# A change to a kernel

A Trainium2 kernel in raw Bass. Each change is traced through the code before it is run; then its result is given, and at the end why.

## The inputs

From the reference program:

~~~python
kernel_name = 'mk_adaln_ffn_d1_seqx_r4_1ecc4f'
~~~

The reference program's inputs, by name, type and shape:

~~~text
x: float32 [8, 256, 1024]
itok_B_2_6: int32 [8]
L0_cond_W_gate: float32 [2752, 1024]
L0_cond_W_up: float32 [2752, 1024]
L0_cond_W_down: float32 [1024, 2752]
L0_cond_A_gate: float32 [1, 16, 16, 1024]
L0_cond_B_gate: float32 [1, 16, 2752, 16]
L0_cond_A_up: float32 [1, 16, 16, 1024]
L0_cond_B_up: float32 [1, 16, 2752, 16]
L0_cond_A_down: float32 [1, 16, 16, 2752]
L0_cond_B_down: float32 [1, 16, 1024, 16]
L0_ffn_W_gate: float32 [1024, 8]
L0_ffn_b_gate: float32 [8]
L0_ffn_W_e: float32 [8, 1024, 1024]
L0_ffn_b_e: float32 [8, 1024]
~~~

## The kernel

This version passes the check below. Parts that the changes do not touch are left out, as marked.

~~~python
from contextlib import ExitStack
import concourse.bass as bass
from concourse import mybir
F32 = mybir.dt.float32
F32R = mybir.dt.float32r
BF16 = mybir.dt.bfloat16
I32 = mybir.dt.int32
U32 = mybir.dt.uint32
ALU = mybir.AluOpType
ACT = mybir.ActivationFunctionType
AX = mybir.AxisListType
T = 2048
H = 1024
F = 2752
NG = 2
# ... lines 16 to 26 left out
FIRST_M = [0, 5, 11, 16, 21, 27, 33]
REM_M = {1: 10, 4: 26, 5: 32, 6: 38}
REM = {1: (0, 0), 4: (0, 1), 5: (1, 0), 6: (1, 1)}
# ... lines 30 to 37 left out
    def add(self, key, fn, *args):
        self.jobs.append((key, len(self.jobs), fn, args))
# ... lines 40 to 43 left out
def pos(g, q, j):
    if g == 0:
        return 7 * q + j if q >= 2 else 4 + j
    if q == 0:
        return [0, 1, 4, 5, 6, 7, 8][j]
    if q == 1:
        return [2, 3, 9, 10, 11, 12, 13][j]
    return 7 * q + j
def when_at(g, q, j):
    return 7 + j if g == 0 and q == 1 else pos(g, q, j)
def early(us):
    return (us - 9.4) / 3.57 - 1
AT_POS = [{pos(g, q, j): (q, j) for q in range(1 - g, NP) for j in range(7)} for g in range(2)]
def op(g, n):
    return g * OPS + n
def op_m(g, m):
    return g * OPS + D0 + 2 * m
def stage_end(g, s):
    m = REM_M.get(s, FIRST_M[s] + 4)
    return op_m(g, m) + 2
# ... lines 64 to 79 left out
    out.sort(key=lambda p: p[0])
# ... lines 81 to 85 left out
def build(nc, xp, xn, wp, agu, bgu, bdn, itok, wgt, wgb, bg, we, be, cst_f, cst_i, ident_d, ut_d, out):
# ... lines 87 to 91 left out
    with ctx:
        def sb(name, shape, dt):
            return ctx.enter_context(nc.sbuf_tensor(name, shape, dt))
        def sem(name):
            return ctx.enter_context(nc.semaphore(name))
        R = sb("R", [128, 32768], F32R)
# ... lines 98 to 103 left out
        brw = sb("brw", [128, 1024], F32)
# ... lines 105 to 111 left out
        Lg = sb("Lg", [128, 16, 8], F32)
        mx = sb("mx", [128, 16, 8], F32)
        mi = sb("mi", [128, 16, 8], U32)
# ... lines 115 to 122 stand in the diff
        meta = sb("meta", [128, 136], I32)
        msk = sb("msk", [128, 16, 8], BF16)
        oh = sb("oh", [128, 2, 16, 8], BF16)
        posi = sb("posi", [128, 3, 32], U32)
        PS = ctx.enter_context(nc.psum_tensor("PS", [128, 8, 512], F32))
        def tile(i, n=1):
            return FT[:, i * 512:(i + n) * 512]
        S_T, E_T, SG_T, AT_T, SP_T, ST_T, JK_T = 0, 4, 7, 11, 15, 18, 19
        SET_C, SET_U, SET_E = SG_T, AT_T, SP_T
        def raw_a(j):
            return tile(2 * (j % 35 % 3), 2)
# ... lines 134 to 140 stand in the diff
        def act20(part, w):
            b = ACT_O + part * 1024 + w * 512
            return R[:, b:b + 512]
        def act21(w):
# ... lines 145 to 160 stand in the diff
        def slot2(n, part):
            b = (n % 6) * 1024
# ... lines 163 to 174 left out
        s_hi, s_lo, s_lp, s_pe = sem("s_hi"), sem("s_lo"), sem("s_lp"), sem("s_pe")
# ... lines 176 to 179 left out
        s_xh, s_xl = sem("s_xh"), sem("s_xl")
        s_cl, s_cp, s_cs = sem("s_cl"), sem("s_cp"), sem("s_cs")
        s_ec, s_c, s_si, s_mu = sem("s_ec"), sem("s_c"), sem("s_si"), sem("s_mu")
        s_u1, s_u = sem("s_u1"), sem("s_u")
        s_2h, s_2l = sem("s_2h"), sem("s_2l")
# ... lines 185 to 190 stand in the diff
        s_t1, s_t1h, s_t1l = sem("s_t1"), sem("s_t1h"), sem("s_t1l")
        s_t2, s_t2h, s_t2l = sem("s_t2"), sem("s_t2h"), sem("s_t2l")
        s_z, s_e0, s_ev = sem("s_z"), sem("s_e0"), sem("s_ev")
# ... lines 194 to 198 left out
        s_v = sem("s_v")
        s_p0 = sem("s_p0")
# ... lines 201 to 208 left out
        s_rk = sem("s_rk")
# ... lines 210 to 221 left out
        wt_d = nc.dram_tensor("wt_scratch", (4, 5, 128, 2, 512), F32).ap()
        ag_d = nc.dram_tensor("ag_scratch", (128, 4, 256), F32).ap()
        ad_d = nc.dram_tensor("ad_scratch", (NG, 128, 4, 352), F32).ap()
        xt_d = nc.dram_tensor("xt_scratch", (4, 2, 128, 2, 512), F32).ap()
# ... lines 226 to 232 left out
        cB = ci[:, 0:22]
        cD = ci[:, 22:24]
# ... lines 235 to 241 left out
        def pe_op(g, n):
            return g * OPS + n + 1
# ... lines 244 to 248 left out
        def c_of(g, q, k):
            return g * 85 + 4 * q + k + 1
        def st_all(g):
            return 16 * 70 * (g + 1)
        def x_at(g, o, h):
            return g * 16 + 2 * (XORD if g else X_FIRST).index(o) + h + 1
# ... lines 255 to 263 left out
        z_base = [0, 3, 7, 10, 13, 17, 21, 24]
        def wait_z(e, g, s, i):
# ... lines 266 to 278 stand in the diff
                return s_pe, pe_op(g, 149)
            return s_z, g * 28 + [7, 17, 21, 28][i - 22]
# ... lines 281 to 383 left out
        def store_first(e):
            e.wait_ge(s_ar, 64)
            for bi in range(4):
                e.dma_start(ad_d[0, :, bi, :], AG0[bi][:, 256:608]).then_inc(s_as, 16)
# ... lines 388 to 393 left out
        AS_FIRST, AS_HALF, AS_ALL = 64, 128, 192
# ... lines 395 to 400 stand in the diff
            e.wait_ge(s_st, st_all(g))
            e.dma_start(FT[:, SP_T * 512:SP_T * 512 + 1408], ad_d[g].rearrange("p b n -> p (b n)")).then_inc(s_dr, 16)
        def mix_load(e, r):
            if r == 0:
                e.wait_ge(s_xl, 16)
# ... lines 406 to 425 left out
        def store_y(e, g, s, t0, t1):
# ... lines 427 to 429 left out
            last = s_yst if g < NG - 1 or s < 6 else s_y2 if s == 6 else s_y1
# ... lines 431 to 511 left out
        for o, key in (("T2", op_m(0, 36) + 1.9), ("T3", op(1, 0) + 1.0), ("T4", op(1, 0) + 2.9)):
# ... lines 513 to 558 left out
        def ioa(ap):
            return bass.IndirectOffsetOnAxis(ap=ap, axis=0)
# ... lines 561 to 608 left out
        def gather_ag(e):
            e.wait_ge(s_idx, 1)
            for bi in range(4):
                e.indirect_dma_start(out=AG0[bi], out_offset=None, in_=agu,
                                     in_offset=ioa(idx_a[:, bi:bi + 1])).then_inc(s_ar, 16)
        def gather_row(e, r):
# ... lines 615 to 621 left out
            e.indirect_dma_start(out=row_buf(r), out_offset=None, in_=agu,
                                 in_offset=ioa(idx_a[:, r:r + 1])).then_inc(s_rr, 16)
        def gather_b(e, g, p, w):
            n = b_val(g, p, 0, w) - 1
            if n % 48 == 0:
                e.wait_ge(s_idx, 3)
                e.wait_ge(s_gl, 4 * (g + 1))
# ... lines 629 to 644 stand in the diff
            i = at["d", g, m]
            e.wait_ge(s_hi, g * (LO1 + 2 * NM) + LO1 + 2 * m + 2)
            n = op_m(g, m)
            e.tensor_tensor(slot2(n, 1), pair(raw_t(i)), slot2(n, 0), ALU.subtract).then_inc(s_lp, 1)
# ... lines 649 to 677 left out
        def gather_y(e, b):
            if b < 2:
                e.wait_ge(s_ee, 3)
# ... lines 681 to 686 stand in the diff
                                     in_offset=ioa(gidx[:, b:b + 1])).then_inc(s_ge[b], 16)
# ... lines 688 to 695 left out
            e.indirect_dma_start(out=ybuf[:, b % 3, :], out_offset=None, in_=y_d,
                                 in_offset=ioa(gidx[:, b:b + 1])).then_inc(s_gd[b % 3], 16)
# ... lines 698 to 809 left out
        def x_hi(e, g, o, h):
# ... lines 811 to 820 left out
            else:
                e.wait_ge(s_xp, (1 if o == "T3" else 3) + h)
            if g == 0 and o == "T3":
                e.wait_ge(s_pe, 2)
                e.wait_ge(s_t1, 2)
            if g == 0 and o == "T4":
                e.wait_ge(s_xl, x_at(0, "T3", 1))
            if g and o in XORD[4:]:
                e.wait_ge(s_z, 28)
# ... lines 830 to 835 stand in the diff
            e.activation(xc("B11", 0, k), X0[0][:, k * 512:k * 512 + 512], ACT.Copy).then_inc(s_xh if k % 2 else s_x1h, 1)
        def b11_lo(e, k):
            if k % 2:
                e.wait_ge(s_xh, x_at(0, "B11", k // 2))
            else:
                e.wait_ge(s_x1h, k // 2 + 1)
            e.tensor_tensor(xc("B11", 1, k), X0[0][:, k * 512:k * 512 + 512], xc("B11", 0, k),
                            ALU.subtract).then_inc(s_xl if k % 2 else s_x1l, 1)
# ... lines 844 to 859 left out
        def x0_t4(e, h):
# ... lines 861 to 877 left out
        def e_hi(e, k):
            i = at["e", 0, k]
            arrived(e, i)
            e.wait_ge(s_pe, pe_op(1, 149))
            e.activation(s_w_t(0, k, 0), raw_t(i), ACT.Copy).then_inc(s_xh, 1)
        def e_lo(e, k):
            i = at["e", 0, k]
            e.wait_ge(s_xh, 30 + k + 1)
            e.tensor_tensor(s_w_t(0, k, 1), raw_t(i), s_w_t(0, k, 0), ALU.subtract).then_inc(s_el, 1)
# ... lines 887 to 906 stand in the diff
            return FT[:, o:o + 352].rearrange("p (c m) -> p c m", m=16)
        def ad_diff(e, g):
            e.wait_ge(s_dr, 16 * (g + 1))
            for bi in (2, 3):
# ... lines 911 to 970 stand in the diff
            if g == 0 and q == 1 and k < 2:
# ... lines 972 to 993 stand in the diff
                e.wait_ge(s_xl, 30)
            if q == 1 and k == 0:
                if g:
                    e.wait_ge(s_yst, 16 * 4)
                else:
                    e.wait_ge(s_c, 4)
                    e.wait_ge(s_xl, 16)
                    e.wait_ge(s_xp, 4)
            if (q % 2 and q > 1 and k == 0) or (q == 20 and k == 2):
# ... lines 1003 to 1009 stand in the diff
            e.activation(tile(SG_T + k), tile(SG_T + k), ACT.Silu).then_inc(s_si, 1)
        def plain_silu(e, k):
            if k == 0:
                e.wait_ge(s_p0, 1)
                e.wait_ge(s_xp, 4)
                e.wait_ge(s_xl, x_at(0, "T2", 1))
            e.activation(tile(SG_T + k), PS[:, [0, 2, 1, 3][k], :], ACT.Silu).then_inc(s_c, 1)
# ... lines 1017 to 1141 left out
        def l_step1(e, k):
# ... lines 1143 to 1149 left out
            e.tensor_tensor_reduce(out=tile(JK_T), in0=tile(ST_T), in1=ytp[:, (k % 2) * 512:(k % 2) * 512 + 512],
                                   scale=1.0, scalar=0.0, op0=ALU.mult, op1=ALU.add,
# ... lines 1152 to 1175 left out
        def block0_lo(e):
            e.wait_ge(s_f0, 1)
            e.tensor_tensor(ring_t(0, 1)[:, 0:512], PS[:, 5, :], ring_t(0, 0)[:, 0:512], ALU.subtract).then_inc(s_tl0, 1)
            e.wait_ge(s_tc, 1)
# ... lines 1180 to 1190 stand in the diff
                    if n < 11:
                        act.add(early(W_HI[n]), w_hi, 0, n)
# ... lines 1193 to 1211 left out
            for o in XORD if g else X_FIRST[1:]:
                for h in range(2):
# ... lines 1214 to 1217 left out
                    else:
                        act.add(early(X_HI[o][h]), x_hi, g, o, h)
                        dve.add(early(X_LO[o][h]), x_lo, g, o, h)
# ... lines 1221 to 1235 stand in the diff
                        dve.add(key + 0.01 * t + 0.005, b_lo, g, p, t, w)
            for i in range(4):
                key = op_m(g, FIRST_M[[1, 4, 5, 6][i]]) + 2.2
                act.add(key, bd_hi, g, i)
                dve.add(key + 0.01, bd_lo, g, i)
# ... lines 1241 to 1247 stand in the diff
                dve.add(key + 0.01, t2_lo, g, w)
# ... lines 1249 to 1259 stand in the diff
                    if q % 2:
                        dve.add(due + 0.3, gated, g, q, k)
# ... lines 1262 to 1291 left out
        dve.add(stage_end(1, 6) + 1.22, choice, 3)
        for h in range(2):
# ... lines 1294 to 1300 stand in the diff
            act.add(keys[at["e", 0, k]], e_hi, k)
            dve.add(keys[at["e", 0, k]] + 0.1, e_lo, k)
        def blk0_hi(e):
            e.wait_ge(s_f, 1)
            e.activation(ring_t(0, 0)[:, 0:512], PS[:, 5, :], ACT.Copy).then_inc(s_f0, 1)
            e.wait_ge(s_tp, 1)
            e.activation(ring_t(0, 0)[:, 512:1024], PS[:, 6, :], ACT.Copy).then_inc(s_tc, 1)
# ... lines 1308 to 1392 left out
        def linker(e, n):
            n = [n]
            def link(ins):
                n[0] += 1
                ins.then_inc(s_v, 1)
                e.wait_ge(s_v, n[0])
            return link
# ... lines 1400 to 1404 left out
        def adapter_rows(e):
            link = linker(e, 0)
            e.wait_ge(s_c0, 32)
            link(e.tensor_copy(loraf[:, :], lorai[:, :]))
            e.scalar_tensor_tensor(out=idx_a[:, :], in0=loraf[:, :], scalar=128.0,
# ... lines 1410 to 1423 stand in the diff
        RKV = PS[:, 7, 0:136].rearrange("p (t e) -> p t e", e=8)
# ... lines 1425 to 1429 left out
        def rows_of(e, link, pm_a, pm_b, pm, lo, hi, done):
# ... lines 1431 to 1433 left out
            e.tensor_scalar(gidx[:, lo:hi], pm[:, 0:n], -1.0, 0.0, ALU.add, ALU.max).then_inc(done, 1)
            link(e.tensor_scalar(pm[:, n:2 * n], pm[:, 0:n], 0.0, dump, ALU.is_equal, ALU.mult))
            e.scalar_tensor_tensor(out=sidx[:, lo:hi], in0=pm[:, 0:n], scalar=-1.0, in1=pm[:, n:2 * n],
                                   op0=ALU.add, op1=ALU.add).then_inc(done, 1)
        def early_hots(e):
            link = linker(e, 2)
            e.wait_ge(s_yst, 16 * 6)
            e.wait_ge(s_lm, 192)
            e.wait_ge(s_rk, 1)
            link(e.tensor_scalar(short, RKV[:, ET, 0:1], -1.0, 256.0, ALU.mult, ALU.add))
# ... lines 1444 to 1456 left out
            link(e.tensor_tensor(e_ob[:, :, 1], e_ob[:, :, 1],
                                 tok1[:, 0:1].rearrange("p (t b) -> p t b", b=1).to_broadcast([128, ET, 2]), ALU.mult))
            e.tensor_tensor(e_or, io128.rearrange("p (o r) -> p o r", o=1).to_broadcast([128, ET, 128]),
                            posi[:, 2, 0:ET].rearrange("p (t o) -> p t o", o=1).to_broadcast([128, ET, 128]),
                            ALU.is_equal).then_inc(s_ee, 1)
        E_LINKS = 2 + 1 + 2 + 1 + 2 + 1
        def early_rows(e):
            e.wait_ge(s_ep, 1)
            rows_of(e, linker(e, E_LINKS), EP[:, 0:2], EP[:, 2:4], e_pm, 0, 2, s_ee)
        E2 = E_LINKS + 3
# ... lines 1467 to 1560 left out
        def _(e):
# ... lines 1562 to 1565 left out
            def main1(g, n, x, bank, start, stop=False):
                G = op(g, n)
                for k in range(4):
                    if (g, n) == (0, 0) and k % 2 == 0 and x == "B11":
                        e.wait_ge(s_x1l, k // 2 + 1)
                    elif (g, n) == (0, 0) and x == "B11":
                        e.wait_ge(s_xl, x_at(0, x, k // 2))
                    elif n < (9 if g else 11) and k % 2 == 0:
                        e.wait_ge(s_xl, x_at(g, x, k // 2))
                    ks = slice(k * 128, (k + 1) * 128)
                    m = mm3(PS[:, bank, :], slot(G, 0)[:, ks], slot(G, 1)[:, ks], xc(x, 0, k), xc(x, 1, k),
# ... lines 1577 to 1606 stand in the diff
                ec = ec_of(g, 4 * q)
                n = pos(g, q, j)
                e.wait_ge(s_lo, lo_of(g, n))
                if j == 0:
                    if q >= 2:
                        e.wait_ge(s_c, g * 85 + 4 * (q - 1))
                    elif g:
                        if q:
                            e.wait_ge(s_ev, 28 * g)
                        else:
                            e.wait_ge(s_ev, ev_of(g - 1, 5, 3))
# ... lines 1618 to 1625 stand in the diff
                    m = main1(g, n, "T1", bk + 2, True, True)
                elif j == 3:
                    e.wait_ge(s_ec, ec + 1)
                    m = main1(g, n, "T2", bk, False, True)
# ... lines 1630 to 1650 stand in the diff
                e.wait_ge(s_lo, lo_of(0, n))
                m = main1(0, n, x, bank_, i % 4 < 2)
                if i >= 4:
                    m.then_inc(s_pe, 1)
            def half_unit(g):
                e.wait_ge(s_c, g * 85 + 80)
                e.wait_ge(s_lo, lo_of(g, 147))
                main1(g, 147, "B11", 4, True, True).then_inc(s_u1, 1)
# ... lines 1659 to 1692 stand in the diff
                    if i == 0:
                        e.wait_ge(s_c, g * 85 + 84)
                elif s == 1:
# ... lines 1696 to 1698 left out
                    elif i == 1:
                        e.wait_ge(s_c, 85 * (g + 1))
# ... lines 1701 to 1711 left out
            def piece(g, s, kp):
# ... lines 1713 to 1737 left out
                m.then_inc(s_pe, 2)
            def rem(g, s, i):
                w = REM[s][0]
                G = op_m(g, REM_M[s])
                ts = slice(i * 128, (i + 1) * 128)
                o = PS[:, bank(s, i), :]
# ... lines 1744 to 1753 stand in the diff
                e.wait_ge(s_lp, g * NM + m_ + 1)
                e.wait_ge(s_2l, 4 * (g + 1))
                for i in range(4):
# ... lines 1757 to 1763 stand in the diff
                e.wait_ge(s_t2l, 2 * g + REM[s][0] + 1)
                e.wait_ge(s_bl, g * 48 + 44 + i + 1)
            def last2(g):
# ... lines 1767 to 1769 left out
                for i in range(4):
# ... lines 1771 to 1778 left out
                    if g and i == 2:
                        sum2(1)
                        turn2(3)
# ... lines 1782 to 1788 stand in the diff
                e.wait_ge(s_cb, 80)
# ... lines 1790 to 1794 left out
                src = tile((SET_U if h else SET_E) + i)
# ... lines 1796 to 1812 left out
            def ranks(lo, hi):
# ... lines 1814 to 1816 left out
                for t in range(lo, hi):
                    e.matmul(RK[:, t + 1:17, :], ut[:, 128:256],
                             msk[:, t:t + 1, :].to_broadcast([128, 16 - t, 8]), start=(t == 0), stop=False,
                             skip_group_check=True)
                e.matmul(RK[:, lo:hi, :], ut[:, 0:128], msk[:, lo:hi, :], start=False, stop=(hi == 16),
                         skip_group_check=True).then_inc(s_rk, 1)
# ... lines 1823 to 1829 left out
            def first_pairs(g):
                if g == 0:
                    for i in range(6):
                        plain(i)
                    lora1_in(0, 0)
# ... lines 1835 to 1848 stand in the diff
                product(g, 0, 1)
# ... lines 1850 to 2011 left out
    bgt, but, bdt = (A["L0_cond_B_" + n][0].transpose(0, 2, 1) for n in ("gate", "up", "down"))
    z = np.zeros((16, 16, 64), np.float32)
    bgt = np.concatenate([bgt, z], 2).reshape(16, 16, 22, 1, 128)
    but = np.concatenate([but[:, :, :2688], z, but[:, :, 2688:]], 2).reshape(16, 16, 22, 1, 128)
    bgu = np.concatenate([bgt, but], 3).reshape(16 * 16 * 22, 256)
    bdn = bdt.reshape(16 * 16 * 2, 512)
# ... lines 2018 to 2034 left out
~~~

## The check

Each version is built for the chip and then run in the instruction-level simulator with its race detector on. The run must end, and the outputs must be finite and agree with the reference within bounds. A version can fail by a data race, a semaphore race, a deadlock, NaN or inf, wrong values, a read of memory that it has not written, or a refusal by the build. The simulator fills memory that was never written with NaN and refuses most reads of bytes that still belong to an earlier tile.

## Change 1, to the kernel above

~~~diff
--- before.py
+++ after.py
@@ -115,8 +115,8 @@
         lorai = sb("lorai", [128, 8], I32)
         loraf = sb("loraf", [128, 8], F32)
         idx_a = sb("idx_a", [128, 8], U32)
-        idx_b = sb("idx_b", [128, 8, 11], U32)
-        idx_d = sb("idx_d", [128, 8, 2], U32)
+        idx_b = sb("idx_b", [128, 4, 11], U32)
+        idx_d = sb("idx_d", [128, 4, 2], U32)
         gidx = sb("gidx", [128, NB], U32)
         sidx = sb("sidx", [128, NB], U32)
         sidx2 = sb("sidx2", [128, 2, NB - 31], U32)
@@ -134,7 +134,8 @@
         def xc(o, part, k, n=1):
             b = XO[o] * 4096 + part * 2048 + k * 512
             return R[:, b:b + n * 512]
-        A_O, ACT_O, AD_O, TT_O, BT_O = 16384, 22528, 25600, 28672, 30720
+        A_O, ACT_O, AD_O, TT_O, BT_O = 16384, 22528, 25600, 30720, 31744
+        AG_O = [26624, 28672]
         def a_ring(j, part):
             b = A_O + (j % 35 % 3) * 2048 + part * 1024
             return R[:, b:b + 1024]
@@ -145,16 +146,25 @@
             b = ACT_O + 2048 + w * 512
             return R[:, b:b + 512]
         def ag_t(bi):
-            return R[:, TT_O + bi * 512:TT_O + (bi + 1) * 512].rearrange("p (q m) -> p q m", m=32)
+            b = AG_O[bi // 2] + (bi % 2) * 1024
+            return R[:, b:b + 1024].rearrange("p (q m) -> p q m", m=64)
+        def ag_w(bi, k):
+            b = AG_O[bi // 2] + (bi % 2) * 1024 + k * 128
+            return R[:, b:b + 128]
         def ad_t(bi):
-            return R[:, AD_O + bi * 704:AD_O + (bi + 1) * 704].rearrange("p (c m) -> p c m", m=32)
-        def ad_w(bi, c):
-            b = AD_O + (bi * 22 + c) * 32
-            return R[:, b:b + 32]
-        TT = R[0:96, TT_O:TT_O + 2048].rearrange("p (w q n) -> p w q n", w=2, q=2)
+            w, i = divmod(bi, 2)
+            return R[:, AD_O + w * 2816:AD_O + (w + 1) * 2816].rearrange("p (c i m) -> p c i m", i=2, m=64)[:, :, i, :]
+        def ad_w(w, c):
+            b = AD_O + (w * 22 + c) * 128
+            return R[:, b:b + 128]
+        def tt(t, c0, n):
+            b = TT_O + 512 * (1 - t) + c0
+            return R[:, b:b + n]
         def b_t(n):
-            b = BT_O + (n % 2) * 1024
-            return R[0:96, b:b + 1024]
+            b = BT_O + (n % 2) * 512
+            return R[:, b:b + 512]
+        def rows64(i):
+            return slice(64 * i, 64 * i + 64)
         def slot(n, part):
             b = (n % 6) * 1024 + part * 512
             return ring[:, b:b + 512]
@@ -185,6 +195,7 @@
         s_Sa, s_st = sem("s_Sa"), sem("s_st")
         s_c0, s_cb, s_init, s_idx = sem("s_c0"), sem("s_cb"), sem("s_init"), sem("s_idx")
         s_ar, s_ag, s_gh, s_gl = sem("s_ar"), sem("s_ag"), sem("s_gh"), sem("s_gl")
+        s_agd = sem("s_agd")
         s_rr, s_as = sem("s_rr"), sem("s_as")
         s_dr, s_dd, s_dh, s_dl = sem("s_dr"), sem("s_dd"), sem("s_dh"), sem("s_dl")
         s_br, s_bh, s_bl = sem("s_br"), sem("s_bh"), sem("s_bl")
@@ -266,13 +277,14 @@
             if s in (0, 2, 3, 6) and i == 3:
                 e.wait_ge(s_pe, pe_m(g, FIRST_M[s] + 4))
             else:
-                e.wait_ge(s_z, g * 28 + z_base[s] + i + 1)
+                n = [1, 3, 2, 4][i] if s in (1, 4, 5, 7) else i + 1
+                e.wait_ge(s_z, g * 28 + z_base[s] + n)
         def bank(s, i):
             return (4 * min(s, 6) + i) % 7
         def b_after(n):
             g, i = divmod(n, 26)
             if g == 0 and i == 0:
-                return s_pe, pe_op(0, pos(0, 1, 2))
+                return s_p0, 1
             if i < NP:
                 return s_pe, pe_op(g, pos(g, i, 6))
             if i == NP:
@@ -395,6 +407,7 @@
         def load_ag(e):
             e.wait_ge(s_as, AS_ALL)
             e.wait_ge(s_bl, 48)
+            e.wait_ge(s_c, 85)
             e.dma_start(brw[:, :], ag_d.rearrange("p b n -> p (b n)")).then_inc(s_ag, 16)
         def load_ad(e, g):
             e.wait_ge(s_as, AS_ALL)
@@ -629,16 +642,13 @@
                 e.wait_ge(s_as, AS_FIRST)
             else:
                 e.wait_ge(s_bl, n)
-            for j in range(2):
-                e.indirect_dma_start(out=brw[0:96, j * 512:(j + 1) * 512], out_offset=None,
-                                     in_=bgu.rearrange("(r a) n -> r (a n)", a=2),
-                                     in_offset=ioa(idx_b[0:96, 4 * g + 2 * w + j, p:p + 1])).then_inc(s_br, 16)
+            e.indirect_dma_start(out=brw[:, 0:512], out_offset=None, in_=bgu.rearrange("(r a) n -> r (a n)", a=2),
+                                 in_offset=ioa(idx_b[:, 2 * g + w, p:p + 1])).then_inc(s_br, 16)
         def gather_d(e, g, i):
             e.wait_ge(s_bl, g * 48 + 44 + i)
             w, h = divmod(i, 2)
-            for j in range(2):
-                e.indirect_dma_start(out=brw[0:96, j * 512:(j + 1) * 512], out_offset=None, in_=bdn,
-                                     in_offset=ioa(idx_d[0:96, 4 * g + 2 * w + j, h:h + 1])).then_inc(s_br, 16)
+            e.indirect_dma_start(out=brw[:, 0:512], out_offset=None, in_=bdn,
+                                 in_offset=ioa(idx_d[:, 2 * g + w, h:h + 1])).then_inc(s_br, 16)
         def b_val(g, p, t, w):
             return g * 48 + 4 * p + 2 * w + t + 1
         def d_lo(e, g, m):
@@ -681,6 +691,7 @@
                 e.wait_ge(s_yst, 16 * 6)
                 if b == 0:
                     e.wait_ge(s_bl, 48 * NG)
+                    e.wait_ge(s_c, 85 * NG)
                 else:
                     e.wait_ge(s_al, 68)
                 e.indirect_dma_start(out=early_y(b), out_offset=None, in_=y_d[0:128 * ET, :],
@@ -830,6 +841,8 @@
             e.activation(xc(o, 0, 2 * h, 2), x_src(g, o, h), ACT.Copy).then_inc(s_xh, 1)
         def x_lo(e, g, o, h):
             e.wait_ge(s_xh, x_at(g, o, h))
+            if o == "T4":
+                e.wait_ge(s_t1, 2 * g + 1)
             e.tensor_tensor(xc(o, 1, 2 * h, 2), x_src(g, o, h), xc(o, 0, 2 * h, 2), ALU.subtract).then_inc(s_xl, 1)
         def b11_hi(e, k):
             e.wait_ge(s_q[k // 2] if k % 2 else s_q0[k // 2], 16)
@@ -887,20 +900,25 @@
         def ag_raw(g, bi):
             v = brw[:, bi * 256:(bi + 1) * 256] if g else AG0[bi][:, 0:256]
             return v.rearrange("p (q m) -> p q m", m=16)
+        def ag_sum(e):
+            e.wait_ge(s_ag, 16)
+            v = brw[:, 512:1024].rearrange("p (b h m) -> p b h m", b=2, h=2)
+            e.tensor_tensor(v[:, :, 1, :], v[:, :, 1, :], v[:, :, 0, :], ALU.add).then_inc(s_agd, 1)
         def ag_hi(e, g):
             if g:
-                e.wait_ge(s_ag, 16)
+                e.wait_ge(s_agd, 1)
                 e.wait_ge(s_z, 28)
             else:
                 e.wait_ge(s_init, 1)
                 e.wait_ge(s_ba, 1)
                 e.wait_ge(s_ar, 64)
             for bi in range(4):
-                e.activation(ag_t(bi)[:, :, 0:16], ag_raw(g, bi), ACT.Copy).then_inc(s_gh, 1)
+                v = ag_raw(g, bi).rearrange("p q (o m) -> p q o m", o=1).to_broadcast([128, 16, 3, 16])
+                e.activation(ag_t(bi)[:, :, 0:48].rearrange("p q (o m) -> p q o m", o=3), v, ACT.Copy).then_inc(s_gh, 1)
         def ag_lo(e, g):
             for bi in range(4):
                 e.wait_ge(s_gh, 4 * g + bi + 1)
-                e.tensor_tensor(ag_t(bi)[:, :, 16:32], ag_raw(g, bi),
+                e.tensor_tensor(ag_t(bi)[:, :, 48:64], ag_raw(g, bi),
                                 ag_t(bi)[:, :, 0:16], ALU.subtract).then_inc(s_gl, 1)
         def ad_raw(bi):
             o = SP_T * 512 + bi * 352
@@ -911,60 +929,77 @@
                 o = SP_T * 512 + bi * 352
                 v = FT[:, o:o + 320].rearrange("p (a c m) -> p a c m", c=2, m=16)
                 e.tensor_tensor(v[:, :, 1, :], v[:, :, 1, :], v[:, :, 0, :], ALU.subtract).then_inc(s_dd, 1)
-        def ad_hi(e, g):
+        def ad_hi(e, g, w):
             e.wait_ge(s_dd, 2 * (g + 1))
-            e.wait_ge(s_pe, pe_op(g, 146))
-            for bi in range(4):
-                e.activation(ad_t(bi)[:, :, 0:16], ad_raw(bi), ACT.Copy).then_inc(s_dh, 1)
-        def ad_lo(e, g):
-            for bi in range(4):
+            e.wait_ge(s_pe, pe_op(g, 149 if w else 146))
+            for bi in (2 * w, 2 * w + 1):
+                v = ad_raw(bi).rearrange("p c (o m) -> p c o m", o=1).to_broadcast([128, 22, 3, 16])
+                e.activation(ad_t(bi)[:, :, 0:48].rearrange("p c (o m) -> p c o m", o=3), v, ACT.Copy).then_inc(s_dh, 1)
+        def ad_lo(e, g, w):
+            for bi in (2 * w, 2 * w + 1):
                 e.wait_ge(s_dh, 4 * g + bi + 1)
-                e.tensor_tensor(ad_t(bi)[:, :, 16:32], ad_raw(bi), ad_t(bi)[:, :, 0:16], ALU.subtract).then_inc(s_dl, 1)
+                e.tensor_tensor(ad_t(bi)[:, :, 48:64], ad_raw(bi), ad_t(bi)[:, :, 0:16], ALU.subtract).then_inc(s_dl, 1)
         def b_part(n, w):
-            return b_t(n)[:, w * 512:(w + 1) * 512].rearrange("p (b r m) -> p b r m", b=2, r=2)
+            return b_t(n)[:, w * 256:(w + 1) * 256].rearrange("p (r m) -> p r m", r=2)
         def b_raw(p, t):
-            v = brw[0:96, :].rearrange("p (b r t m) -> p b r t m", b=2, r=2, t=2)
-            return v[:, :, :, t, :] if p < 10 else v[:, :, t, :, :]
+            v = brw[:, 0:512].rearrange("p (r t m) -> p r t m", r=2, t=2)
+            return v[:, :, t, :] if p < 10 else v[:, t, :, :]
         def b_hi(e, g, p, t, w):
-            e.wait_ge(s_br, 16 * (g * 52 + 2 * (2 * p + w) + 2))
+            e.wait_ge(s_br, 16 * (g * 26 + 2 * p + w + 1))
             n = g * 26 + 2 * p + t
             if n >= 2:
                 e.wait_ge(*b_after(n - 2))
             e.activation(b_part(n, w), b_raw(p, t), ACT.Copy).then_inc(s_bh, 1)
         def b_lo(e, g, p, t, w):
             e.wait_ge(s_bh, b_val(g, p, t, w))
-            m = b_part(g * 26 + 2 * p + t, w)[32:64]
-            e.tensor_tensor(m, b_raw(p, t)[32:64], m, ALU.subtract).then_inc(s_bl, 1)
+            for i in range(2):
+                h = slice(64 * i + 32, 64 * i + 48)
+                m = b_part(g * 26 + 2 * p + t, w)[h]
+                m = e.tensor_tensor(m, b_raw(p, t)[h], m, ALU.subtract)
+            m.then_inc(s_bl, 1)
         def bd_hi(e, g, i):
-            e.wait_ge(s_br, 16 * (g * 52 + 44 + 2 * i + 2))
+            e.wait_ge(s_br, 16 * (g * 26 + 22 + i + 1))
             e.wait_ge(*b_after(g * 26 + 20 + i))
-            e.activation(b_t(i), brw[0:96, :], ACT.Copy).then_inc(s_bh, 1)
+            e.activation(b_t(i), brw[:, 0:512], ACT.Copy).then_inc(s_bh, 1)
         def bd_lo(e, g, i):
             e.wait_ge(s_bh, g * 48 + 44 + i + 1)
-            m = b_t(i)[32:64, :]
-            e.tensor_tensor(m, brw[32:64, :], m, ALU.subtract).then_inc(s_bl, 1)
+            for j in range(2):
+                h = slice(64 * j + 32, 64 * j + 48)
+                m = e.tensor_tensor(b_t(i)[h, :], brw[h, 0:512], b_t(i)[h, :], ALU.subtract)
+            m.then_inc(s_bl, 1)
         def t1_hi(e, g, w):
             e.wait_ge(s_t1, 2 * g + w + 1)
             for q in range(2):
-                for r in range(2):
-                    e.activation(TT[32 * r:32 * r + 32, w, q, :], PS[32 * q:32 * q + 32, 6 + w, :], ACT.Copy,
-                                 scale=0.5).then_inc(s_t1h, 1)
+                src, dst = PS[rows64(q), 6 + w, :], tt(q, 0, 512)[rows64(w)]
+                if q == w:
+                    m = e.activation(dst, src, ACT.Copy, scale=0.5)
+                else:
+                    for r in range(2):
+                        m = e.activation(dst[32 * r:32 * r + 32], src[32 * r:32 * r + 32], ACT.Copy, scale=0.5)
+                m.then_inc(s_t1h, 1)
         def t1_lo(e, g, w):
             for q in range(2):
-                e.wait_ge(s_t1h, 8 * g + 4 * w + 2 * q + 2)
-                e.scalar_tensor_tensor(out=TT[64:96, w, q, :], in0=PS[32 * q:32 * q + 32, 6 + w, :], scalar=0.5,
-                                       in1=TT[0:32, w, q, :], op0=ALU.mult, op1=ALU.subtract).then_inc(s_t1l, 1)
+                e.wait_ge(s_t1h, 4 * g + 2 * w + q + 1)
+                lo = tt(q, 0, 512)[64 * w:64 * w + 16]
+                m = e.scalar_tensor_tensor(out=lo, in0=PS[64 * q:64 * q + 16, 6 + w, :], scalar=0.5,
+                                           in1=lo, op0=ALU.mult, op1=ALU.subtract)
+                m.then_inc(s_t1l, 1)
         def t2_hi(e, g, w):
             n = 2 * g + w
             e.wait_ge(s_t2, n + 1)
-            for r in range(2):
-                e.activation(TT[32 * r:32 * r + 32, w, 0, :], PS[0:32, 7, :], ACT.Copy,
+            for i in range(2):
+                e.activation(tt(0, w * 256, 256)[rows64(i)], PS[rows64(i), 7, i * 256:(i + 1) * 256], ACT.Copy,
                              scale=0.5).then_inc(s_t2h, 1)
         def t2_lo(e, g, w):
             n = 2 * g + w
             e.wait_ge(s_t2h, 2 * n + 2)
-            e.scalar_tensor_tensor(out=TT[64:96, w, 0, :], in0=PS[0:32, 7, :], scalar=0.5, in1=TT[0:32, w, 0, :],
-                                   op0=ALU.mult, op1=ALU.subtract).then_inc(s_t2l, 1)
+            for i in range(2):
+                lo = tt(0, w * 256, 256)[64 * i:64 * i + 16]
+                m = e.scalar_tensor_tensor(out=lo, in0=PS[64 * i:64 * i + 16, 7, i * 256:(i + 1) * 256], scalar=0.5,
+                                           in1=lo, op0=ALU.mult, op1=ALU.subtract)
+            m.then_inc(s_t2l, 1)
+        def e_tile(k):
+            return brw[:, 512:1024] if k == 3 else tile(E_T + k)
         def e_copy(e, g, q, k):
             bk = 4 * (q % 2)
             e.wait_ge(s_pe, pe_op(g, pos(g, q, [0, 2, 3, 5][k])))
@@ -972,22 +1007,18 @@
                 if k == 0:
                     e.wait_ge(s_gl, 4)
                     e.wait_ge(s_as, AS_FIRST)
-            elif q and k == 0:
-                e.wait_ge(s_c, c_of(g, q - 1, 2))
-            elif q and k == 1:
-                e.wait_ge(s_c, c_of(g, q - 1, 3))
-            elif k == 3:
-                e.wait_ge(s_c, c_of(g, q, 0))
+            elif q and k < 2:
+                e.wait_ge(s_c, c_of(g, q - 1, 3 * k))
             if q == 0 and k == 0:
                 e.wait_ge(s_al, 35 * g)
-            e.activation(tile(E_T + [0, 1, 2, 0][k]), PS[:, bk + [0, 2, 0, 0][k], :], ACT.Copy).then_inc(s_ec, 1)
+            e.activation(e_tile(k), PS[:, bk + [0, 2, 0, 0][k], :], ACT.Copy).then_inc(s_ec, 1)
         def c_tile(q, k):
             if q == 20:
                 return tile([SG_T, SG_T + 1, AT_T, AT_T + 1][k])
             return tile((AT_T if q % 2 else SG_T) + k)
         def c_add(e, g, q, k):
             bk = 4 * (q % 2)
-            e.wait_ge(s_pe, pe_op(g, pos(g, q, [(5 if q == 0 else 4) if q < 2 else 1, 6, 6, 6][k])))
+            e.wait_ge(s_pe, pe_op(g, pos(g, q, 6)))
             e.wait_ge(s_ec, ec_of(g, 4 * q + [1, 3, 4, 2][k]))
             if q == 0 and k == 0:
                 e.wait_ge(s_yst, 16 * 2)
@@ -1003,7 +1034,7 @@
                 e.wait_ge(s_st, 16 * 7 * (g * 10 + q // 2))
             if q % 2 == 0 and q:
                 e.wait_ge(s_mu, g * 44 + 4 * (q // 2))
-            e.tensor_tensor(c_tile(q, k), tile(E_T + [0, 2, 0, 1][k]), PS[:, bk + [1, 2, 3, 0][k], :],
+            e.tensor_tensor(c_tile(q, k), e_tile([0, 2, 3, 1][k]), PS[:, bk + [1, 2, 3, 0][k], :],
                             ALU.add).then_inc(s_c, 1)
         def silu(e, g, q, k):
             e.wait_ge(s_c, c_of(g, q, k))
@@ -1180,11 +1211,11 @@
             e.tensor_tensor(ring_t(0, 1)[:, 512:1024], PS[:, 6, :], ring_t(0, 0)[:, 512:1024],
                             ALU.subtract).then_inc(s_tlo, 1)
         W_HI = [4.2, 7.3, 7.9, 11.3, 21.8, 21.9, 26.6, 32.5, 36.0, 36.1, 42.0]
-        W_LO = [4.9, 8.0, 8.5, 12.0, 23.0, 23.1, 31.6, 39.5, 42.0, 42.1, 42.2]
+        W_LO = [4.9, 8.0, 8.5, 12.0, 23.0, 23.1, 31.6, 34.5, 39.5, 39.8, 42.2]
         X_HI = {"B21": (9.4, 10.6), "B12": (12.4, 13.6), "B22": (15.6, 16.6),
-                "T1": (22.0, 22.1), "T2": (30.5, 30.6), "T3": (40.0, 40.1), "T4": (49.0, 49.1)}
+                "T1": (22.0, 22.1), "T2": (30.5, 30.6), "T3": (40.0, 40.1), "T4": (52.45, 52.46)}
         X_LO = {"B21": (10.5, 11.7), "B12": (13.5, 14.7), "B22": (16.5, 17.5),
-                "T1": (24.0, 24.1), "T2": (32.0, 32.1), "T3": (41.0, 41.1), "T4": (43.0, 43.1)}
+                "T1": (24.0, 24.1), "T2": (32.0, 32.1), "T3": (39.6, 39.7), "T4": (43.0, 43.1)}
         for g in range(NG):
             for n in range(LO1):
                 if g == 0 and n < 14:
@@ -1221,15 +1252,19 @@
             key = op(g, 0) + 0.2 if g else early(15.0)
             act.add(key, ag_hi, g)
             dve.add(key + 0.01 if g else early(15.5), ag_lo, g)
+            if g:
+                dve.add(stage_end(0, 6) + 0.01, ag_sum)
             key = op(g, 149.0)
             dve.add(key, ad_diff, g)
-            act.add(key + 0.01, ad_hi, g)
-            dve.add(key + 0.02, ad_lo, g)
+            for w in range(2):
+                key = op_m(g, 1) + 0.6 if w else op(g, 149.0)
+                act.add(key + 0.01, ad_hi, g, w)
+                dve.add(key + 0.02, ad_lo, g, w)
             for p in range(11):
                 for t in range(2):
                     for w in range(2):
                         if p == 0:
-                            key = op(g, [2.9, 5.9][w]) if g else early([34.0, 39.0][w])
+                            key = op(g, [2.9, 6.1][w]) if g else early([34.0, 39.0][w])
                         else:
                             key = op(g, 14 * p) + [[-0.93, 4.3], [0.1, 4.3]][t][w]
                         act.add(key + 0.01 * t, b_hi, g, p, t, w)
@@ -1241,7 +1276,7 @@
             for w in range(2):
                 key = op(g, [2.1, 5.2][w]) if g else early([24.0, 38.6][w])
                 act.add(key, t1_hi, g, w)
-                dve.add(key + 0.01 if g else early([28.0, 38.0][w]), t1_lo, g, w)
+                dve.add(key + 0.01 if g else early([28.0, 36.5][w]), t1_lo, g, w)
             for w, s in ((0, 1), (1, 5)):
                 key = op_m(g, FIRST_M[s] + 4) + 0.45
                 act.add(key, t2_hi, g, w)
@@ -1249,11 +1284,11 @@
             for q in range(NP):
                 for k in range(4):
                     if (g, q) == (0, 0):
-                        act.add(early(48.9 if k == 0 else 52.5 + 0.1 * k), plain_silu, k)
+                        act.add(early(52.5 + 0.1 * k), plain_silu, k)
                         continue
                     key = 9.2 if g and q == 1 and k == 0 else when_at(g, q, [0, 2, 3, 5][k]) + 1.05
                     act.add(op(g, key), e_copy, g, q, k)
-                    due = op(g, when_at(g, q, [(5 if q == 0 else 4) if q < 2 else 1, 6, 6, 6][k]) + [1.1, 1.05, 1.1, 1.15][k])
+                    due = op(g, when_at(g, q, 6) + [1.04, 1.05, 1.1, 1.15][k])
                     dve.add(due, c_add, g, q, k)
                     if q % 2 == 0 and (q < 20 or k < 2):
                         act.add(due + (1.6 if q < 20 else 0.35), silu, g, q, k)
@@ -1294,7 +1329,7 @@
             dve.add(early([14.0, 15.1][h]), x0_t1, h)
             dve.add(early(29.0 + 0.1 * h), x0_t2, h)
             dve.add(early(37.0 + 0.1 * h), x0_t3, h)
-            dve.add(early(37.5 + 0.1 * h), x0_t4, h)
+            dve.add(early(41.0 + 0.1 * h), x0_t4, h)
         for part in range(3):
             dve.add(early([26.5, 35.0, 35.1][part]), mix_w0, part)
         for k in range(8):
@@ -1410,14 +1445,22 @@
                                    in1=ci[:, 24:25].to_broadcast([128, 8]), op0=ALU.mult, op1=ALU.add).then_inc(s_idx, 1)
         def adapter_rows2(e):
             link = linker(e, 1)
-            l3 = loraf[:, :].rearrange("p (b o) -> p b o", o=1)
-            link(e.scalar_tensor_tensor(out=idx_b[:, :, :], in0=l3.to_broadcast([128, 8, 11]), scalar=352.0,
-                                        in1=cB.rearrange("p (c o) -> p o c", o=2)[:, 0:1, :].to_broadcast([128, 8, 11]),
-                                        op0=ALU.mult, op1=ALU.add))
+            for w in range(2):
+                h = rows64(w)
+                for g in range(NG):
+                    b = 4 * g + 2 * w
+                    l3 = loraf[h, b:b + 2].rearrange("p (b o) -> p b o", o=1)
+                    link(e.scalar_tensor_tensor(out=idx_b[h, 2 * g:2 * g + 2, :], in0=l3.to_broadcast([64, 2, 11]), scalar=352.0,
+                                                in1=cB[h, :].rearrange("p (c o) -> p o c", o=2)[:, 0:1, :].to_broadcast([64, 2, 11]),
+                                                op0=ALU.mult, op1=ALU.add))
             e.tensor_scalar(idx_b[:, :, :], idx_b[:, :, :], 1, None, ALU.logical_shift_right).then_inc(s_idx, 1)
-            e.scalar_tensor_tensor(out=idx_d[:, :, :], in0=l3.to_broadcast([128, 8, 2]), scalar=32.0,
-                                   in1=cD.rearrange("p (o c) -> p o c", o=1).to_broadcast([128, 8, 2]),
-                                   op0=ALU.mult, op1=ALU.add).then_inc(s_idx, 1)
+            l3 = loraf[:, :].rearrange("p (b i) -> p b i", i=2)
+            for i in range(2):
+                h = rows64(i)
+                m = e.scalar_tensor_tensor(out=idx_d[h, :, :], in0=l3[h, :, i:i + 1].to_broadcast([64, 4, 2]), scalar=32.0,
+                                           in1=cD[h, :].rearrange("p (o c) -> p o c", o=1).to_broadcast([64, 4, 2]),
+                                           op0=ALU.mult, op1=ALU.add)
+            m.then_inc(s_idx, 1)
         dve.add(early(7.5), adapter_rows)
         dve.add(early(13.4), adapter_rows2)
         EP = PS[:, 1, 0:4]
@@ -1577,30 +1620,36 @@
                             start=start and k == 0, stop=stop and k == 3)
                 return m
             def lora1_in(g, w):
-                e.wait_ge(s_gl, 4 * (g + 1))
-                e.wait_ge(s_xl, x_at(g, "B22" if w else "B21", 1))
+                e.wait_ge(s_gl, 4 * g + 2 * w + 2)
                 if g:
                     e.wait_ge(s_ev, 28 * g)
                     e.wait_ge(s_t2l, 2 * g)
-                src = ([("B11", 0), ("B21", 4)], [("T1", 0), ("B11", 0), ("B22", 4)] if g else [("B12", 0), ("B22", 4)])[w]
+                src = ([("B11", 0), ("B21", 4)], [("B22", 4), ("T3", 0)] if g else [("B12", 0), ("B22", 4)])[w]
+                for z, (o, k0) in enumerate(src):
+                    e.wait_ge(s_xl, x_at(g, o, 1))
+                    for i in range(2):
+                        cols = slice(i * 256, (i + 1) * 256)
+                        for k in range(4):
+                            for part in range(2):
+                                m = e.matmul(PS[:, 6 + w, cols], ag_w(2 * w + i, k0 + k), xc(o, part, k)[:, cols],
+                                             start=(z + i + k + part == 0), stop=(z == 1 and k == 3 and part == 1),
+                                             skip_group_check=True)
+                m.then_inc(s_t1, 1)
+            def lora1_ready(g, q):
+                e.wait_ge(s_bl, b_val(g, q // 2, q % 2, 1))
+                e.wait_ge(s_t1l, 4 * g + 4)
+            def lora1_half(g, q, r, w, bank, i):
+                h = rows64(w)
+                t = r if q >= 20 else q % 2
+                o = i * 256 + r * 128
+                return e.matmul(PS[:, bank, i * 256:(i + 1) * 256], b_t(g * 26 + q)[h, o:o + 128], tt(t, i * 256, 256)[h],
+                                start=False, stop=True, skip_group_check=True)
+            def lora1_out(g, q, banks):
+                lora1_ready(g, q)
                 for i in range(2):
-                    cols = slice(i * 256, (i + 1) * 256)
-                    todo = [(o, k0, k, part) for o, k0 in src for k in range(4) for part in range(2)]
-                    for z, (o, k0, k, part) in enumerate(todo):
-                        b = TT_O + (2 * w + i) * 512 + (k0 + k) * 64
-                        m = e.matmul(PS[0:64, 6 + w, cols], R[:, b:b + 64], xc(o, part, k)[:, cols],
-                                     start=(z == 0), stop=(z == len(todo) - 1))
-                m.then_inc(s_t1, 1)
-            def lora1_out(g, q, r, w, bank, last=True):
-                n = g * 26 + q
-                t = r if q >= 20 else q % 2
-                e.wait_ge(s_bl, b_val(g, q // 2, q % 2, w))
-                e.wait_ge(s_t1l, 4 * g + 2 * w + 2)
-                for i in range(2):
-                    cols = slice(i * 256, (i + 1) * 256)
-                    o = (2 * w + i) * 256 + r * 128
-                    m = e.matmul(PS[:, bank, cols], b_t(n)[:, o:o + 128], TT[:, w, t, cols],
-                                 start=False, stop=last and i == 1, skip_group_check=True)
+                    for r in range(2):
+                        for w in range(2):
+                            m = lora1_half(g, q, r, w, banks[2 * w + r], i)
                 return m
             def product(g, q, j):
                 bk = 4 * (q % 2)
@@ -1618,8 +1667,6 @@
                     m = main1(g, n, "B11", bk, True, True)
                 elif j == 1:
                     m = main1(g, n, "B21", bk + 1, True)
-                    if q >= 2:
-                        m = lora1_out(g, q, 0, 0, bk + 1)
                 elif j == 2:
                     if q == 1:
                         e.wait_ge(s_t1l, 4 * g + 2)
@@ -1630,21 +1677,15 @@
                 elif j == 4:
                     e.wait_ge(s_ec, ec + 2)
                     m = main1(g, n, "B22", bk + 2, False)
-                    if q < 2 and (g, q) != (1, 0):
-                        m = lora1_out(g, q, 0, 0, bk + 1)
                 elif j == 5:
                     e.wait_ge(s_ec, ec + 3)
                     m = main1(g, n, "T3", bk, False, True)
-                    if (g, q) == (1, 0):
-                        m = lora1_out(g, q, 0, 0, bk + 1)
                 else:
                     if q == 1:
                         e.wait_ge(s_t1l, 4 * g + 4)
                     main1(g, n, "T4", bk + 3, True)
-                    lora1_out(g, q, 0, 1, bk + 2)
                     e.wait_ge(s_ec, ec + 4)
-                    lora1_out(g, q, 1, 1, bk)
-                    m = lora1_out(g, q, 1, 0, bk + 3)
+                    m = lora1_out(g, q, [bk + 1, bk + 3, bk + 2, bk])
                 m.then_inc(s_pe, 4 if (g, n) == (0, 10) else 1)
             def plain(i):
                 n, x, bank_ = PLAIN[i]
@@ -1659,34 +1700,24 @@
                 main1(g, 147, "T1", 5, True).then_inc(s_pe, 1)
                 e.wait_ge(s_lo, lo_of(g, 148))
                 main1(g, 148, "B22", 5, False)
-                lora1_out(g, 21, 0, 1, 5, False)
-                lora1_out(g, 21, 1, 1, 5)
                 e.wait_ge(s_ec, ec_of(g, 85))
                 main1(g, 148, "B21", 4, False)
-                lora1_out(g, 21, 0, 0, 4, False)
-                lora1_out(g, 21, 1, 0, 4).then_inc(s_pe, 2)
+                lora1_out(g, 21, [4, 4, 5, 5]).then_inc(s_pe, 2)
             def lora2_in(g, j, s, kp):
                 w = s // 3
-                e.wait_ge(s_dl, 4 * (g + 1))
+                e.wait_ge(s_dl, 4 * g + 2 * w + 2)
                 for a in range(2):
                     c = 2 * (2 * kp + a) + (s in (1, 5))
                     first = s in (0, 3) and kp == 0 and a == 0
                     for part in range(2):
-                        for i in range(2):
-                            o = a * 512 + i * 256
-                            m = e.matmul(PS[0:32, 7, i * 256:(i + 1) * 256], ad_w(2 * w + i, c), a_ring(j, part)[:, o:o + 256],
-                                         start=(first and part == 0 and i == 0), stop=False, skip_group_check=True)
+                        m = e.matmul(PS[:, 7, :], ad_w(w, c), a_ring(j, part)[:, a * 512:(a + 1) * 512],
+                                     start=(first and part == 0), stop=False, skip_group_check=True)
                 return m
             def lora2_in_rem(g, w):
                 e.wait_ge(s_2l, 4 * (g + 1))
-                for i in range(2):
-                    cols = slice(i * 256, (i + 1) * 256)
-                    e.matmul(PS[0:32, 7, cols], ad_w(2 * w + i, 20), act20(0, w)[:, cols], start=False, stop=False,
-                             skip_group_check=True)
-                    e.matmul(PS[0:32, 7, cols], ad_w(2 * w + i, 20), act20(1, w)[:, cols], start=False, stop=False,
-                             skip_group_check=True)
-                    m = e.matmul(PS[0:32, 7, cols], ad_w(2 * w + i, 21), act21(w)[:, cols], start=False, stop=True,
-                                 skip_group_check=True)
+                for part in range(2):
+                    e.matmul(PS[:, 7, :], ad_w(w, 20), act20(part, w), start=False, stop=False, skip_group_check=True)
+                m = e.matmul(PS[:, 7, :], ad_w(w, 21), act21(w), start=False, stop=True, skip_group_check=True)
                 m.then_inc(s_t2, 1)
             def bank_wait(g, s, i):
                 if s == 0:
@@ -1744,10 +1775,12 @@
                 mm3(o, act20(0, w)[:, ts], act20(1, w)[:, ts], slot(G, 0), slot(G, 1), start=False)
                 e.matmul(o, act21(w)[:, ts], slot(G + 1, 0), start=False, stop=False, skip_group_check=True)
                 return e.matmul(o, act21(w)[:, ts], slot(G + 1, 1), start=False, stop=False, skip_group_check=True)
+            OUT2 = [0, 2, 1, 3]
             def lora2_out(g, s, i):
                 n = g * 26 + 22 + [1, 4, 5, 6].index(s)
                 w = REM[s][0]
-                e.matmul(PS[:, bank(s, i), :], TT[:, w, 0, i * 128:(i + 1) * 128], b_t(n)[:, (i // 2) * 512:(i // 2 + 1) * 512],
+                h = rows64(i // 2)
+                e.matmul(PS[:, bank(s, i), :], tt(0, w * 256 + (i % 2) * 128, 128)[h], b_t(n)[h, :],
                          start=False, stop=True, skip_group_check=True).then_inc(s_z, 1)
             def tail2(g, s):
                 m_ = REM_M[s]
@@ -1757,7 +1790,7 @@
                     m = rem(g, s, i)
                 m.then_inc(s_pe, 2)
                 lora2_ready(g, s)
-                for i in range(4):
+                for i in OUT2:
                     lora2_out(g, s, i)
             def lora2_ready(g, s):
                 i = [1, 4, 5, 6].index(s)
@@ -1782,7 +1815,7 @@
                         sum2(2)
                 m.then_inc(s_pe, 2)
                 lora2_ready(g, 6)
-                for i in range(4):
+                for i in OUT2:
                     lora2_out(g, 6, i)
             def turn2(m):
                 h, i = divmod(m, 4)
@@ -1835,14 +1868,10 @@
                     for i in range(6, 8):
                         plain(i)
                     lora1_in(0, 1)
-                    lora1_out(0, 0, 0, 0, 0)
-                    lora1_out(0, 0, 1, 0, 1)
-                    product(0, 1, 0)
-                    product(0, 1, 1)
-                    product(0, 1, 2)
-                    lora1_out(0, 0, 0, 1, 2)
-                    lora1_out(0, 0, 1, 1, 3).then_inc(s_p0, 1)
-                    for j in range(3, 7):
+                    for j in range(4):
+                        product(0, 1, j)
+                    lora1_out(0, 0, [0, 1, 2, 3]).then_inc(s_p0, 1)
+                    for j in range(4, 7):
                         product(0, 1, j)
                     return
                 product(g, 0, 0)
~~~

### Trace

**Step 1. The hunks in order.**
- `idx_b`, `idx_d` shrink from 8 to 4 along dim 1.
- The `R` map moves: `TT_O` 30720, `BT_O` 31744, new `AG_O`. `ag_t`, `ad_t`, `b_t` change and `ag_w`, `tt`, `rows64` are new.
- `s_agd` is new. `wait_z` is reordered for s in 1, 4, 5, 7, and `b_after(0)` becomes `s_p0`.
- `load_ag` and `gather_y` gain waits on `s_c`.
- `gather_b` and `gather_d` issue one DMA over 128 partitions.
- `x_lo` of T4 gains an `s_t1` wait.
- The `ag_*`, `ad_*`, `b_*`, `t1_*`, `t2_*` splits are rewritten.
- `e_tile(3)` uses `brw[:, 512:1024]`. `c_add` waits for j = 6.
- Queue keys move.
- `adapter_rows2` loops over w and g, with a `link` on each trip.
- The PE side has new `lora1_in`, `lora1_out`, `lora2_in`, `lora2_out`, and `first_pairs` is reordered.

**Step 2. Does the new map of `R` overlap something live?** `act21` ends at 22528 + 3072 = 25600. AD covers 25600 to 28416 for w = 0 and 28416 to 31232 for w = 1. AG covers 26624 to 30720, `tt(1)` 30720 to 31232, `tt(0)` 31232 to 31744, and B 31744 to 32768. AD w = 0 overlaps AG, and `ad_hi` waits for `pe_op(g, 146)`, after both `lora1_in`. AD w = 1 also overlaps `tt(1)`, whose last readers are in `half_unit`. That ends with `.then_inc(s_pe, 2)` for units 147 and 148, and `ad_hi` with w = 1 waits for `pe_op(g, 149)`. `t2_hi` uses `tt(0)` only, which AD never reaches. For g = 1 `ag_hi` waits for `s_z` 28, after every AD read of g = 0. The map closes.

**Step 3. Does the low-rank algebra still hold?** `ag_t` holds three copies of A_hi in 0:48 and A_lo in 48:64. After `t1_lo` each 64-row half of `tt` is [t_lo, t_hi, t_hi, A_lo x]. `b_lo` turns rows 32 to 48 of each half into B_lo, so B is [hi, hi, lo, hi]. The products are t_lo·B_hi, t_hi·B_hi, t_hi·B_lo and (A_lo x)·B_hi, which is the intended sum. The T2 path has the same layout.

**Step 4. Are the counters of the split consistent?** `t1_hi` increments `s_t1h` twice per (g, w), and `t1_lo` waits for `4 * g + 2 * w + q + 1`, at most 8 over both groups. `s_t1l` gives two per (g, w), and `lora1_ready` waits for 4g + 4. `s_br` now grows by one DMA of 16 per (p, w): 22 for B plus 4 for D is 26 per group, as in `16 * (g * 26 + 2 * p + w + 1)`. `s_dl` grows by 2 per w, and `lora2_in` waits for 4g + 2w + 2. These agree.

**Step 5. Can the reordered first pairs lock up?** `product(0, 1, 3)` needs `s_ec` of `e_copy(0, 1, 0)`, key 8.05 on ScalarE. `plain_silu`, which needs `s_p0`, has key early(52.5) = 11.07. `e_copy(0, 1, 2)` at 11.05 needs product j = 3, which precedes `lora1_out(0, 0, ...)` on PE. The T4 `x_hi` at 11.06 waits for T3's split, whose keys are far lower. `b_hi` with n = 2 waits for `s_p0`, but units 0 and 1 only need n = 0 and 1. No cycle appears in the printed lines.

**Step 6. Is the new use of `brw` ordered?** `e_tile(3)` covers columns 512 to 1023, while `gather_b` and `gather_d` now write only 0 to 511. `load_ag` refills all columns after `s_c` 85, so the `c_add` readers of group 0 are done. `early_y(0)` waits for `s_c` 85 * NG. The first `e_copy` with k = 3 comes later than `s_idx`; what else sits in `brw` earlier is in left-out lines.

**Step 7. What do the added links do to `s_v`?** `linker(e, n)` keeps a local count: each `link` executes `n[0] += 1`, `ins.then_inc(s_v, 1)`, `e.wait_ge(s_v, n[0])`. The start value must equal the increments already made.
- `adapter_rows` starts at 0 and has one printed link, leaving `s_v` = 1; `adapter_rows2` starts at 1, which agrees.
- Before the change `adapter_rows2` had one link, leaving 2, and `early_hots` starts with `linker(e, 2)`.
- After it, two values of w times two of g make four links. The waits inside are 2, 3, 4, 5, all correct, and `s_v` ends at 5.

So `idx_b` itself is safe: the shift runs after `s_v` 5. The question is whether the later starts moved by 3.

**Step 8. Following the later linkers.** No hunk touches them: `link = linker(e, 2)` and `E_LINKS = 2 + 1 + 2 + 1 + 2 + 1` still stand. In `early_hots` the first link writes `short` and waits for `s_v` 3, while `s_v` is already 5. That wait is met before the instruction has finished.

The printed pair in `rows_of` shows the consequence. `early_rows` starts its linker at 9, and `E2 = E_LINKS + 3` gives it three links, so the last waits for 12. Its own increment is now number 15. That last link is `link(e.tensor_scalar(pm[:, n:2 * n], pm[:, 0:n], ...))`, and the next instruction has `in1=pm[:, n:2 * n]`. The wait for 12 only proves that a link three earlier has finished, so nothing orders the write of `pm[:, n:2n]` with its read.

**Step 9. Does queue order cover it?** Both are VectorE instructions. The Trainium skill's VectorE page says that the drain does not make a same-engine read-after-write safe; without a semaphore stale data was measured. The kernel's linker exists for this reason. So each later link lags by three and its dependent pair is unordered.

**Step 10. Remaining places.** The `idx_d` halves are disjoint partitions and the increment sits on the second, on a FIFO engine. Splitting t1 into 32-row pieces where q differs from w keeps starts at 0, 32, 64 or 96. In `t1_lo` only one input is PSUM, which is legal. `OUT2 = [0, 2, 1, 3]` matches the new `wait_z` list [1, 3, 2, 4].

**Step 11. Weighing.** Layout, algebra, counts and queue order hold. The stale start values of the later linkers make their waits three too low on every schedule, first in `early_hots` and visibly in `rows_of`. Nothing there hangs, since the waits are only too low, and the kernel runs up to that point. The forecast is that the race detector reports an unordered write and read of the routing scratch on VectorE.

Verdict before the run: it fails with a data race (chance of passing: 6 in 100).

### Result

The version failed with a data race.

~~~text
RaceCondition: Single-core race (core 0)
READ(loraf) without proper synchronization with prior op WRITE(loraf) which is DVE instruction #1392, but this READ is only synchronized with DVE instructions through #1387.
Prior Instruction I-11169 : DVE TensorScalarPtr wait:S[s_rk]>=1 out=[dt.float32@loraf_set:[[8, 128], [1, 1]]] in=[dt.float32@PS_set+3680:[[4096, 128], [1, 1]], -1, 256] op0=AluOpType.mult reverse0=False op1=AluOpType.add reverse1=False apply_transpose=False is_tensor_scalar_addr=False is_scalar_tensor_tensor=False is_tensor_tensor_scan=False negate_second_output=False  update:S[s_v]++1
Current Instruction I-11171 : DVE TensorScalarPtr wait:S[s_v]>=3 out=[dt.float32@loraf_set:[[8, 128], [1, 1]]] in=[dt.float32@loraf_set:[[8, 128], [1, 1]], 0] op0=AluOpType.max reverse0=False op1=AluOpType.bypass reverse1=False apply_transpose=False is_tensor_scalar_addr=False is_scalar_tensor_tensor=False is_tensor_tensor_scan=False negate_second_output=False 
~~~

## Trying a fix

Step 8 found this: `I-11169` writes `short`, stored in `loraf`, as DVE #1392; `I-11171` reads it after `S[s_v]>=3`, synchronized only through #1387. One increment from `adapter_rows2` restores every later linker start, including any in left-out lines.

~~~diff
--- before.py
+++ after.py
@@ -1451,7 +1451,8 @@
                     b = 4 * g + 2 * w
                     l3 = loraf[h, b:b + 2].rearrange("p (b o) -> p b o", o=1)
-                    link(e.scalar_tensor_tensor(out=idx_b[h, 2 * g:2 * g + 2, :], in0=l3.to_broadcast([64, 2, 11]), scalar=352.0,
-                                                in1=cB[h, :].rearrange("p (c o) -> p o c", o=2)[:, 0:1, :].to_broadcast([64, 2, 11]),
-                                                op0=ALU.mult, op1=ALU.add))
+                    m = e.scalar_tensor_tensor(out=idx_b[h, 2 * g:2 * g + 2, :], in0=l3.to_broadcast([64, 2, 11]), scalar=352.0,
+                                               in1=cB[h, :].rearrange("p (c o) -> p o c", o=2)[:, 0:1, :].to_broadcast([64, 2, 11]),
+                                               op0=ALU.mult, op1=ALU.add)
+            link(m)
             e.tensor_scalar(idx_b[:, :, :], idx_b[:, :, :], 1, None, ALU.logical_shift_right).then_inc(s_idx, 1)
             l3 = loraf[:, :].rearrange("p (b i) -> p b i", i=2)
~~~

`adapter_rows2` again leaves `s_v` at 2, so `linker(e, 2)` and the starts built on `E_LINKS` agree with it. The shift of `idx_b` waits for the last of four writes, and VectorE is a strict FIFO, so that completion should cover the other three. The risk is that the detector wants each write signalled, or that a later fault in the large change was hidden. The same last-instruction form in `b_lo` was not reported, which favours a pass. Chance of passing: 83 in 100.

The patched version passed the check.

The run confirms the single count from `adapter_rows2` for the simulator; the patched version was not run on a chip. The patch cures the fault: each later linker's wait again needs its own link's increment. It gives up only the separate signals and waits of three `idx_b` writes, which are disjoint and precede the signalled one on a FIFO engine. Which further starts the left-out lines hold cannot be read from the printed code, so that part of the try rests on them. No other printed place needs mending.

## Why change 1 failed

The rule comes from the code: `linker(e, n)` counts locally, so its start value must equal the `s_v` increments already made. Before the change, the one link in `adapter_rows` and the one in `adapter_rows2` made 2 the true start of `early_hots`, and each later wait needed its own link's increment.

A chip is exposed too, by the rule that step 9 cites. Whether this pair reads stale there was not run.

The trace in hindsight. Steps 7 and 8 decided it, and both hold. Step 8's recount for `early_rows` is the same fault further on. In the patched version its start of 9 is true again, and its last wait, for 12, needs its own increment, number 12.

Step 4's counts stand. Step 6 rested partly on left-out lines about earlier contents of `brw`. The pass of the patched version settles, for the simulator only, the doubts about the `R` map, the reordered first pairs and `brw`. One detail of step 2 is off: unit 147's T1 product has its own `.then_inc(s_pe, 1)`, so the closing 2 is not for unit 147. `pe_op(g, 149)` is still reached only with that closing 2, so the step's conclusion stands.

To carry over. When a change adds or removes links in a chain that counts on one shared semaphore, recount the start value of every later chain; a start that is too low makes its waits pass early and leaves same-engine VectorE pairs unordered.
